# A change to a kernel

A Trainium2 kernel in raw Bass. Each change is traced through the code before it is run; then its result is given, and at the end why.

## The inputs

From the reference program:

~~~python
kernel_name = 'mk_decoder_postln_d1_seqx_r4_54f300'
~~~

The reference program's inputs, by name, type and shape:

~~~text
x: float32 [1, 2048, 256]
ctx_1024: float32 [1, 1601, 256]
L0_attn_wq: float32 [256, 256]
L0_attn_bq: float32 [256]
L0_attn_wk: float32 [256, 256]
L0_attn_bk: float32 [256]
L0_attn_wv: float32 [256, 256]
L0_attn_bv: float32 [256]
L0_attn_wo: float32 [256, 256]
L0_attn_bo: float32 [256]
L0_xattn_learnable_matrix: float32 [256, 256]
L0_ffn_shared_w1: float32 [1024, 256]
L0_ffn_shared_w2: float32 [256, 1024]
L0_ffn_experts_w1: float32 [8, 1024, 256]
L0_ffn_experts_w2: float32 [8, 256, 1024]
L0_ffn_gate_w: float32 [8, 256]
~~~

## The kernel

This version passes the check below. Parts that the changes do not touch are left out, as marked.

~~~python
import numpy as np
import concourse.bass as bass
from concourse import mybir
from contextlib import ExitStack
S = 2048
D = 256
H = 16
DH = D // H
CTX = 1601
HID = 1024
NE = 8
P = 128
DC = D // P
NT = S // P
QB = 512
NQ = S // QB
TPQ = QB // P
HC = HID // P
CT = (CTX + P - 1) // P
CLAST = CTX - (CT - 1) * P
EPS = 1e-5
NX = NE + 1
WE = 2 * DC * HID
WU = NX * WE // H
TB = 2
TW = TB * P
MAX_TILES = 2 * S // TW + NE - 1
NSLOT = MAX_TILES * TW
ROW = D + 4
BEST_SLOT, TOKEN, GATE, GATE_DIFF = range(D, ROW)
NEG = -1.0e30
WSCALE = 256.0
Q_HALF, K_HALF = (0, 0, 1), (0, 1, 0)
SLOTS = len(Q_HALF)
GROUP = P // 2
MROW = SLOTS * DH
MAX_ROWS = (MROW, GROUP + MROW)
MAX_DMAS = 16 * len(MAX_ROWS)
NSTACK = 4
QUADS = [(qb, 4 * k) for qb in range(NQ) for k in range(qb + 1)]
NQUAD = len(QUADS)
def cut_pieces():
    whole, share = [], {1: [], 2: []}
    for t in range(NT):
        for c in range(0, (t + 1) * P, QB):
            w = min(QB, (t + 1) * P - c)
            if w // P in share:
                share[w // P].append((t, c, w))
            else:
                whole.append(((t, c, w),))
    for quarters, found in share.items():
        per = TPQ // quarters
        whole += [tuple(found[i:i + per]) for i in range(0, len(found), per)]
    return whole
PIECES = cut_pieces()
WIDTH = [sum(w for _, _, w in piece) for piece in PIECES]
NPIECE = len(PIECES)
VW = 32
LAST_QUAD = [max(s for s, (b, _) in enumerate(QUADS) if b == qb) for qb in range(NQ)]
STACK_DMAS = 16 * 2 * 2 * SLOTS
NRING = 3
SCORE_TILES = ((0, 1), (2, 3))
DIAGONAL_TILES = ((0, 3), (1, 2))
EARLY_QUADS = tuple(range(6, NQUAD))
# ... lines 65 to 71 stand in the diff
    ((t, c, w),) = PIECES[n]
    return "n" if w < QB else "d" if c + w == (t + 1) * P else "w"
def deal_pieces():
    left = {}
    for n in range(NPIECE):
        left.setdefault(kind_of(n), []).append(n)
    dealt = [[[x if x in OTHERS else left[x].pop(0) for x in place] for place in places] for places in PLACES]
    assert not any(left.values())
    return dealt
DEALT = deal_pieces()
EARLY_PIECES = [x for s in EARLY_QUADS for place in DEALT[s] for x in place if x not in OTHERS]
def ring_of(h):
    def entry(s, x):
        kind, ahead = OTHERS[x] if x in OTHERS else ("piece", 2 if s in EARLY_QUADS else 1)
        return (kind, h + ahead, 0 if x in OTHERS else x)
    return [[[y for y in (entry(s, x) for x in place) if 0 <= y[1] < H] for place in places] for s, places in enumerate(DEALT)]
RING = [ring_of(h) for h in range(H)]
# ... lines 89 to 95 stand in the diff
FIRST_PIECES = [*range(NPIECE), *EARLY_PIECES]
def group_rows(group, rows):
    return slice(group * GROUP, group * GROUP + rows)
def hide_half(group, part):
    return 0 if group == part else 1
def form_piece(nc, bank, qstack, kstack, ident16, hide_keys, slot, n, group):
    at = 0
    for t, c, w in PIECES[n]:
        diagonal = c + w == (t + 1) * P
        rows = group_rows(group, MROW)
        mm = nc.tensor.matmul(bank[:, at:at + w], qstack[rows, slot, t * P:(t + 1) * P],
                              kstack[rows, slot, c:c + w], start=True, stop=not diagonal)
        at += w
        if diagonal:
            rows = group_rows(group, GROUP)
            for part, (a, b) in enumerate(((0, P), (GROUP, P))):
                copy = hide_half(group, part)
                mm = nc.tensor.matmul(bank[:, at - P + a:at - P + b], ident16[rows, copy], hide_keys[rows, copy, a:b],
                                      start=False, stop=part == 1)
    return mm
def reduce_piece(nc, X, ALU, bank, partial, n):
    found = partial[:].rearrange("p t b -> p (t b)")
    places = [t * NQ + c // QB for t, c, _ in PIECES[n]]
    step = places[1] - places[0] if len(places) > 1 else 1
    assert places == list(range(places[0], places[-1] + 1, step))
    return nc.vector.tensor_reduce(out=found[:, places[0]:places[-1] + 1:step],
                                   in_=bank[:, 0:WIDTH[n]].rearrange("p (k w) -> p k w", k=len(places)), axis=X, op=ALU.max)
def load_stack(sp, qstack, kstack, q_split, k_split, h, slot, signal):
    for group in range(2):
        for s in range(SLOTS):
            at = group * GROUP + s * DH
            for dst, src, half in ((qstack, q_split, Q_HALF[s]), (kstack, k_split, K_HALF[s])):
                sp.dma_start(dst[at:at + DH, slot, :], src[half, bass.ds(h * DH, DH), :]).then_inc(signal, 16)
def decoder_layer(nc, x, xT, ctx_n, ctxT, wq, wk, wv, wo, b_qk, bv, bo, lm, w_all, gT, out):
    f32, f16, bf16, u32 = mybir.dt.float32, mybir.dt.float16, mybir.dt.bfloat16, mybir.dt.uint32
    ALU = mybir.AluOpType
    ACT = mybir.ActivationFunctionType
    X = mybir.AxisListType.X
    q_split = nc.dram_tensor("q_split", (2, D, S), f16).ap()
    k_split = nc.dram_tensor("k_split", (2, D, S), f16).ap()
    w_split_d = nc.dram_tensor("w_split_d", (2, P, NX * WE), f16).ap()
    sorted_x = nc.dram_tensor("sorted_x", (NSLOT, ROW), f32).ap()
    by_token = nc.dram_tensor("by_token", (3 * S + NSLOT, D), f32).ap()
    whole = ExitStack()
    with whole:
        def keep(name, shape, dt):
            return whole.enter_context(nc.sbuf_tensor(name, shape, dt))
        rows = keep("rows", [P, NT, ROW], f32)
        res = rows[:, :, 0:D]
        mats = keep("mats", [P, 2 * DC * D], f32)
        wo_split = mats[:, 0:DC * D].bitcast(f16).rearrange("p (s c n) -> p s c n", s=2, c=DC)
        xm = mats[:, DC * D:].rearrange("p (c n) -> p c n", c=DC)
        gate_split = keep("gate_split", [P, 2, DC, NE], f16)
        ident32 = keep("ident32", [P, P], f32)
        eps_col = keep("eps_col", [P, 1], f32)
        slot_of = keep("slot_of", [P, 2, NT], u32)
        column_of = keep("column_of", [P, MAX_TILES], u32)
        with ExitStack() as two:
            attn = two.enter_context(nc.sbuf_tensor("attn", [P, NT, DH + D], f32))
            with ExitStack() as three:
                bo_rows = three.enter_context(nc.sbuf_tensor("bo_rows", [P, D], f32))
                values = three.enter_context(nc.sbuf_tensor("values", [P, H, NT, VW], f32))
                qstack = three.enter_context(nc.sbuf_tensor("qstack", [P, NSTACK, S], f16))
                kstack = three.enter_context(nc.sbuf_tensor("kstack", [P, NSTACK, S], f16))
                ident16 = three.enter_context(nc.sbuf_tensor("ident16", [P, 2, P], bf16))
                hide_keys = three.enter_context(nc.sbuf_tensor("hide_keys", [P, 2, P], bf16))
                partial = three.enter_context(nc.sbuf_tensor("partial", [P, NT, NQ], f32))
                neg_max = three.enter_context(nc.sbuf_tensor("neg_max", [P, NT], f32))
                max_row = three.enter_context(nc.sbuf_tensor("max_row", [NT, P], f16))
                hide_queries = three.enter_context(nc.sbuf_tensor("hide_queries", [P, 2, P], bf16))
                zeros16 = three.enter_context(nc.sbuf_tensor("zeros16", [P, P], bf16))
                ones16 = three.enter_context(nc.sbuf_tensor("ones16", [P, QB], bf16))
                fold = three.enter_context(nc.sbuf_tensor("fold", [P, VW], f32))
# ... lines 169 to 172 left out
                project(nc, f32, f16, ALU, ACT, x, xT, ctx_n, ctxT, wq, wk, wv, wo, b_qk, bv, bo, lm, gT,
                        q_split, k_split, res, wo_split, xm, gate_split, bo_rows, ident32, eps_col,
                        attn, values, qstack, kstack, ident16, hide_keys, partial, X, neg_max, max_row,
                        hide_queries, zeros16, ones16, fold, w_scale, no_token, stack_in, max_in)
                attend(nc, f32, f16, bf16, ALU, ACT, X, q_split, k_split, w_all, w_split_d, res, bo_rows, ident32,
                       attn, values, qstack, kstack, ident16, hide_keys, partial, neg_max, max_row,
                       hide_queries, zeros16, ones16, fold, w_scale, no_token, sorted_x, stack_in, max_in)
            weights = two.enter_context(nc.sbuf_tensor("weights", [P, 2, NX * WE], f16))
            finish(nc, f32, f16, u32, ALU, ACT, X, rows, res, attn, mats, wo_split, xm, gate_split, ident32, eps_col, w_split_d,
                   weights, slot_of, column_of, sorted_x, by_token, out)
def project(nc, f32, f16, ALU, ACT, x, xT, ctx_n, ctxT, wq, wk, wv, wo, b_qk, bv, bo, lm, gT,
            q_split, k_split, res, wo_split, xm, gate_split, bo_rows, ident32, eps_col,
            attn, values, qstack, kstack, ident16, hide_keys, partial, X, neg_max, max_row,
            hide_queries, zeros16, ones16, fold, w_scale, no_token, stack_in, max_in):
    es = ExitStack()
    with es:
        def sb(name, shape, dt):
            return es.enter_context(nc.sbuf_tensor(name, shape, dt))
        def sem(name):
            return es.enter_context(nc.semaphore(name))
# ... lines 193 to 205 left out
        qk32 = sb("qk32", [P, 2, QB], f32)
        qk16 = sb("qk16", [P, 4, 2, QB], f16)
        proj = [es.enter_context(nc.psum_tensor(f"proj{i}", [P, QB], f32)) for i in range(2)]
# ... lines 209 to 224 left out
        OTHERS = 4 * (NQ - 1) + 1
        block = es.enter_context(nc.Block())
        @block.sync
        def _(sp):
            for n, w in enumerate((wq, wk)):
                sp.dma_start(w_in[:, n], w.rearrange("(c p) n -> p c n", p=P)).then_inc(qk_w_in, 16)
            for q in range(NQ):
                cols = slice(q * QB, (q + 1) * QB)
                sp.dma_start(xT_sb[:, :, cols], xT[:, cols].rearrange("(c p) n -> p c n", p=P)).then_inc(xT_in[q], 16)
            for n, w in enumerate((wv, wo)):
                sp.dma_start(w_in[:, 2 + n], w.rearrange("(c p) n -> p c n", p=P)).then_inc(vo_w_in, 16)
            for q in range(NQ):
                for n in range(4):
                    sp.wait_ge(qk_lo, 4 * q + n + 1)
                    what, c = n // 2, n % 2
                    for half in range(2):
                        sp.dma_start((q_split, k_split)[what][half, c * P:(c + 1) * P, q * QB:(q + 1) * QB],
# ... lines 242 to 259 left out
        def _(act):
# ... lines 261 to 265 left out
            nc.scalar.activation(w_split[:, 0:2, 0], w_in[:, 0:2], ACT.Copy).then_inc(hi_done, 1)
            def first_half_x(q):
                cols = slice(q * QB, (q + 1) * QB)
                act.wait_ge(xT_in[q], 16)
                nc.scalar.activation(x_split[:, 0, :, cols], xT_sb[:, :, cols], ACT.Copy).then_inc(hi_done, 1)
            first_half_x(0)
            act.wait_ge(small_in, 16 * 4)
            nc.scalar.activation(bq_scaled[:], b_cols[:, 0], ACT.Copy, scale=0.25).then_inc(bias_scaled, 1)
            act.wait_ge(bias_scaled, 1)
            for g in range(4 * NQ):
                if g % 4 == 0 and g // 4 + 1 < NQ:
                    first_half_x(g // 4 + 1)
                if g == OTHERS:
                    act.wait_ge(vo_w_in, 16 * 2)
                    nc.scalar.activation(w_split[:, 2, 0], w_in[:, 2], ACT.Copy).then_inc(hi_done, 1)
                    nc.scalar.activation(wo_split[:, 0], w_in[:, 3], ACT.Copy).then_inc(hi_done, 1)
                    nc.scalar.activation(gate_split[:, 0], g_in[:], ACT.Copy).then_inc(hi_done, 1)
# ... lines 283 to 286 left out
                nc.scalar.activation(qk32[:, g % 2], proj[g % 2][:], ACT.Identity,
                                     bias=bq_scaled[:, c:c + 1] if what == 0 else b_cols[:, 1, c:c + 1],
                                     scale=DH ** -0.5 if what == 0 else 1.0).then_inc(qk_copied, 1)
# ... lines 290 to 294 left out
        def _(pool):
# ... lines 296 to 304 left out
            nc.gpsimd.memset(values[:, :, :, DH:VW], 0.0).then_inc(pool_zeroed, 1)
# ... lines 306 to 319 left out
            nc.gpsimd.memset(values[:, :, :, DH:DH + 1], 1.0).then_inc(pool_done, 1)
# ... lines 321 to 328 left out
            nc.gpsimd.memset(fold[:], 0.0).then_inc(fold_set, 1)
            for r in range(P // VW):
                pool.wait_ge(fold_set, 1 + r)
                nc.gpsimd.affine_select(out=fold[:], in_=fold[:], compare_op=ALU.not_equal, fill=1.0,
# ... lines 333 to 340 left out
        def _(dve):
# ... lines 342 to 344 left out
            def second_half_x(q):
                cols = slice(q * QB, (q + 1) * QB)
# ... lines 347 to 366 left out
            for t in range(NT):
                dve.wait_ge(v_ready, t + 1)
                nc.vector.tensor_tensor(values[:, :, t, 0:DH], vps[t % 2][:].rearrange("p (h d) -> p h d", d=DH),
                                        bv_rows[:].rearrange("p (h d) -> p h d", d=DH), ALU.add).then_inc(v_done, 1)
# ... lines 371 to 384 left out
        def _(pe):
            products = [(0, 0), (0, 1), (1, 0)]
            for g in range(4 * NQ):
# ... lines 388 to 392 left out
                for k in range(DC):
                    for a, b in products:
                        mm = nc.tensor.matmul(proj[g % 2][:], w_split[:, what, a, k, c * P:(c + 1) * P],
                                              x_split[:, b, k, q * QB:(q + 1) * QB], start=(n == 0), stop=(n == 5))
                        n += 1
                mm.then_inc(qk_ready, 1)
            pe.wait_ge(split_done, 2 + NQ)
            early = 0
            def next_piece():
                nonlocal early
                if early < len(FIRST_PIECES):
                    slot = early // NPIECE
                    if early == NPIECE:
                        pe.wait_ge(stack_in[1], STACK_DMAS)
                    if early == 0:
                        pe.wait_ge(stack_in[0], STACK_DMAS)
                        pe.wait_ge(pool_done, 6)
                        pe.wait_ge(swapped, 16 * 2 * 3)
                    if early < 2:
                        pe.wait_ge(qk_copied, 4 * NQ)
                    else:
                        pe.wait_ge(piece_done, early - 1)
                    form_piece(nc, proj[early % 2], qstack, kstack, ident16, hide_keys, slot,
                               FIRST_PIECES[early], early % 2).then_inc(piece_ready, 1)
                    early += 1
            for t in range(NT):
                if t >= 2:
                    pe.wait_ge(v_done, t - 1)
                n = 0
                for k in range(DC):
                    for a, b in products:
                        mm = nc.tensor.matmul(vps[t % 2][:], x_split[:, a, k, t * P:(t + 1) * P],
                                              w_split[:, 2, b, k], start=(n == 0), stop=(n == 5))
                        n += 1
                mm.then_inc(v_ready, 1)
                if t >= VFIRST:
                    next_piece()
            pe.wait_ge(ctx_in, 16 * 5)
            for t in range(CT):
                n = P if t < CT - 1 else CLAST
                if t >= 2:
                    pe.wait_ge(t_done, t - 1)
                for k in range(DC):
                    mm = nc.tensor.matmul(tps[t % 2][0:n], ctxT_sb[:, k, t * P:t * P + n], lm_sb[:, k],
                                          start=(k == 0), stop=(k == DC - 1))
                mm.then_inc(t_ready, 1)
                next_piece()
            turn_at = NPIECE - early + 2
            assert turn_at < DC * CT
            for c in range(DC):
                for t in range(CT):
                    n = P if t < CT - 1 else CLAST
                    pe.wait_ge(t_done, t + 1)
                    mm = nc.tensor.matmul(mps[:, c], t_act[0:n, t, c * P:(c + 1) * P], ctx_sb[0:n, t],
                                          start=(t == 0), stop=(t == CT - 1))
                    if c * CT + t == turn_at:
                        pe.wait_ge(first_max_found, 1)
                        nc.tensor.transpose(tps[0][0:NT, 0:P], neg_max[:], ident32[:]).then_inc(first_max_turned, 1)
                    next_piece()
            mm.then_inc(m_ready, 1)
            while early < len(FIRST_PIECES):
                next_piece()
def attend(nc, f32, f16, bf16, ALU, ACT, X, q_split, k_split, w_all, w_split_d, res, bo_rows, ident32, attn, values,
           qstack, kstack, ident16, hide_keys, partial, neg_max, max_row, hide_queries, zeros16, ones16, fold, w_scale,
           no_token, sorted_x, stack_in, max_in):
    es = ExitStack()
    with es:
        def sb(name, shape, dt):
            return es.enter_context(nc.sbuf_tensor(name, shape, dt))
        def sem(name):
            return es.enter_context(nc.semaphore(name))
# ... lines 464 to 469 stand in the diff
        scores = [es.enter_context(nc.psum_tensor(f"scores{i}", [P, 2 * QB], f32)) for i in range(2)]
        ring = [es.enter_context(nc.psum_tensor(f"ring{i}", [P, QB], f32)) for i in range(NRING)]
        acc = es.enter_context(nc.psum_tensor("acc", [P, QB], f32))
        scores_ready, exp_done = sem("scores_ready"), sem("exp_done")
# ... lines 474 to 480 stand in the diff
        w_scaled, w_hi, w_lo, biased = sem("w_scaled"), sem("w_hi"), sem("w_lo"), sem("biased")
# ... lines 482 to 487 stand in the diff
            qb, k0 = QUADS[s]
            if k0 != qb * TPQ:
                return [[(j, j % 2 * QB, QB) for j in half] for half in SCORE_TILES]
            return [[(j, QB - (QB - P * j) if (j, n) == (1, 0) else n * QB, QB - P * j) for n, j in enumerate(half)]
                    for half in DIAGONAL_TILES]
        def span(s, half):
            tiles = halves_of(s)[half]
            first = tiles[0][1]
            assert first + tiles[0][2] == tiles[1][1]
            return first, tiles[0][2] + tiles[1][2]
        block = es.enter_context(nc.Block())
        @block.sync
        def _(sp):
            def load_weights(h):
                if h >= 2:
                    sp.wait_ge(w_lo, h - 1)
                sp.dma_start(w_in[:, h % 2], w_all[:, h * WU:(h + 1) * WU]).then_inc(w_loaded[h % 2], 16)
            for h in range(2):
                load_weights(h)
            sp.dma_start(sorted_x.rearrange("(t p) d -> p t d", p=P),
                         no_token[:].broadcast_to([P, NSLOT // P, ROW])).then_inc(rows_stored, 16)
            for h in range(H):
                if h + 1 < H:
                    sp.wait_ge(ring_done, TAKEN[ENTRY_AT["max", h + 1, 0]])
                    for row in MAX_ROWS:
                        sp.dma_start(qstack[row:row + 1, (h + 1) % NSTACK, :], max_row[:, :]).then_inc(max_in, 16)
                if h + NSTACK < H:
                    sp.wait_ge(scores_ready, 4 * NQUAD * (h + 1))
                    load_stack(sp, qstack, kstack, q_split, k_split, h + NSTACK, h % NSTACK, stack_in[h % NSTACK])
                sp.wait_ge(w_lo, h + 1)
                sp.dma_start(w_split_d[:, :, h * WU:(h + 1) * WU].rearrange("a p w -> p a w"),
                             w_out[:, h % 2]).then_inc(w_stored[h % 2], 16)
                if h + 2 < H:
                    load_weights(h + 2)
            for parity in range(2):
                sp.wait_ge(w_stored[parity], 16 * (H // 2))
# ... lines 524 to 529 stand in the diff
                pool.wait_ge(w_loaded[h % 2], h // 2 * 16 + 16)
                nc.gpsimd.tensor_tensor(w_in[:, h % 2], w_in[:, h % 2], w_scale[:].broadcast_to([P, WU]),
                                        ALU.mult).then_inc(w_scaled, 1)
                pool.wait_ge(w_scaled, h + 1)
                nc.gpsimd.tensor_copy(w_out[:, h % 2, 0], w_in[:, h % 2]).then_inc(w_hi, 1)
                pool.wait_ge(w_hi, h + 1)
                nc.gpsimd.tensor_tensor(w_out[:, h % 2, 1], w_in[:, h % 2], w_out[:, h % 2, 0],
                                        ALU.subtract).then_inc(w_lo, 1)
                if h == 1:
                    for g in range(NQ):
                        tiles = slice(g * TPQ, (g + 1) * TPQ)
# ... lines 541 to 546 stand in the diff
            def exps(h, s):
                quad = h * NQUAD + s
                for half in range(2):
                    first, w = span(s, half)
                    act.wait_ge(scores_ready, 2 * (2 * quad + half + 1))
                    if half == 0 and quad >= 2:
                        act.wait_ge(pv_done, quad - 1)
                    at = half * 2 * QB + first
                    nc.scalar.activation(probs[:, s % 2, at:at + w], scores[half][:, first:first + w],
                                         ACT.Exp).then_inc(exp_done, 1)
            def copy_acc(h, qb):
                act.wait_ge(pv_done, h * NQUAD + LAST_QUAD[qb] + 1)
                nc.scalar.activation(acc_sb[:, h % 2, qb], acc[:], ACT.Copy).then_inc(acc_copied, 1)
            def copy_folded(h):
                e = ENTRY_AT["fold", h, 0]
                act.wait_ge(ring_ready, e + 1)
# ... lines 563 to 568 stand in the diff
                    if s == 0 and h > 0:
                        copy_acc(h - 1, NQ - 1)
                    for qb in range(NQ - 1):
                        if s == LAST_QUAD[qb] + 1:
# ... lines 573 to 580 stand in the diff
                qb, k0 = QUADS[s]
                quad, slot = h * NQUAD + s, h % NSTACK
                if quad >= 1:
                    pe.wait_ge(exp_done, 2 * (quad - 1) + half + 1)
                diagonal = k0 == qb * TPQ
                for group, (j, at, w) in enumerate(halves_of(s)[half]):
                    kt = k0 + j
                    used = group_rows(group, MROW + 1)
                    mm = nc.tensor.matmul(scores[half][:, at:at + w], kstack[used, slot, kt * P:(kt + 1) * P],
                                          qstack[used, slot, (qb + 1) * QB - w:(qb + 1) * QB],
                                          start=True, stop=not diagonal)
                    if not diagonal:
                        mm.then_inc(scores_ready, 1)
                if diagonal:
                    for part, b in enumerate((GROUP, P)):
                        for group, (j, at, w) in enumerate(halves_of(s)[half]):
                            copy, used = hide_half(group, part), group_rows(group, GROUP)
                            mm = nc.tensor.matmul(scores[half][:, at:at + b], ident16[used, copy],
                                                  hide_queries[used, copy, 0:b], start=False, stop=part == 1)
                            if part == 1:
                                mm.then_inc(scores_ready, 1)
            def weigh(h, s):
                qb, k0 = QUADS[s]
                pe.wait_ge(exp_done, 2 * (h * NQUAD + s) + 2)
                first, last = k0 == 0, s == LAST_QUAD[qb]
                if first and h * NQ + qb > 0:
                    pe.wait_ge(acc_copied, h * NQ + qb)
                if qb == 0:
                    for j in range(1, TPQ):
                        nc.tensor.matmul(acc[VW * j:VW * (j + 1), 0:P * j], zeros16[:, 0:VW], ones16[:, 0:P * j],
                                         start=True, stop=True)
                for j, at, w in sorted((j, half * 2 * QB + at, w) for half in range(2) for j, at, w in halves_of(s)[half]):
                    mm = nc.tensor.matmul(acc[VW * j:VW * (j + 1), QB - w:QB], values[:, h, k0 + j],
                                          probs[:, s % 2, at:at + w], start=first, stop=last)
                mm.then_inc(pv_done, 1)
            def fold_sums(bank, h):
                pe.wait_ge(acc_copied, (h + 1) * NQ)
                for b in range(NQ):
                    mm = nc.tensor.matmul(bank[VW * b:VW * (b + 1), :], fold[:], acc_sb[:, h % 2, b],
                                          start=True, stop=True)
                return mm
            def turn_sums(bank, h):
                pe.wait_ge(fold_copied, h + 1)
                for t in range(TPQ):
                    mm = nc.tensor.transpose(bank[:, t * P:(t + 1) * P], folded[:, t * P:(t + 1) * P], ident32[:])
                return mm
            given = [0, 0]
            def through_ring(items):
                for item in items:
                    kind, g, n = item
                    e = ENTRY_AT[item]
                    bank = ring[e % NRING]
                    if e >= NRING:
                        wait_taken(pe, e - NRING)
                    if kind == "piece":
                        group = given.index(min(given))
                        given[group] += WIDTH[n]
                        mm = form_piece(nc, bank, qstack, kstack, ident16, hide_keys, g % NSTACK, n, group)
                    elif kind == "max":
                        pe.wait_ge(max_found, g)
                        mm = nc.tensor.transpose(bank[0:NT, 0:P], neg_max[:], ident32[:])
                    elif kind == "fold":
                        mm = fold_sums(bank, g)
                    else:
                        mm = turn_sums(bank, g)
                    mm.then_inc(ring_ready, 1)
            for h in range(H):
                pe.wait_ge(max_in, h * MAX_DMAS + MAX_DMAS)
                for s in range(NQUAD):
                    ahead = h + (2 if s in EARLY_QUADS else 1)
                    if ahead < H and s in (0, EARLY_QUADS[0]):
                        pe.wait_ge(stack_in[ahead % NSTACK], (ahead // NSTACK + 1) * STACK_DMAS)
                    for half in range(2):
                        scores_half(h, s, half)
                        given[:] = [w for _, _, w in halves_of(s)[half]]
                        through_ring(RING[h][s][half])
                    if h * NQUAD + s > 0:
                        weigh(*divmod(h * NQUAD + s - 1, NQUAD))
                    through_ring(RING[h][s][2])
            weigh(H - 1, NQUAD - 1)
# ... lines 661 to 676 stand in the diff
                    reduce_piece(nc, X, ALU, bank, partial, n).then_inc(ring_done, 1)
                    if e == LAST_PIECE[g]:
                        dve.wait_ge(ring_done, TAKEN[e])
# ... lines 680 to 690 stand in the diff
def finish(nc, f32, f16, u32, ALU, ACT, X, rows, res, attn, mats, wo_split, xm, gate_split, ident32, eps_col, w_split_d,
           weights, slot_of, column_of, sorted_x, by_token, out):
    es = ExitStack()
    with es:
        def sb(name, shape, dt):
            return es.enter_context(nc.sbuf_tensor(name, shape, dt))
        def sem(name):
            return es.enter_context(nc.semaphore(name))
        HEAD = 6
        R0, R1 = HEAD, HEAD + MAX_TILES
        NALL = S // TW + MAX_TILES
        HB = QB // TW
        NB = HC // HB
        NG = 4
        NC = S // TW
        HELD = TPQ // TB
        EARLY = NT - TPQ
        BY_POOL = 3
        NI = 3 * NQ
        NM = 2 * NQ
        PADT = NT // 2
        PADE = NE // 2
        work = sb("work", [P, 2 * 2 * DC * QB], f32)
        yT32 = work[:, 0:2 * DC * QB].rearrange("p (i c n) -> p i c n", i=2, c=DC)
        yT = [yT32[:, i].rearrange("p c n -> p (c n)").bitcast(f16).rearrange("p (s c n) -> p s c n", s=2, c=DC)
              for i in range(2)]
        summed = work[:, 2 * DC * QB:].rearrange("p (i t d) -> p i t d", i=2, t=TPQ)
        stats = sb("stats", [P, 2, TPQ, 6], f32)
        mean_var = sb("mean_var", [P, 2, TPQ, 2], f32)
        sd = sb("sd", [P, 2, TPQ], f32)
        rstd = sb("rstd", [P, 2, TPQ], f32)
        shift = sb("shift", [P, 2, TPQ], f32)
        heads = attn[:].rearrange("p t d -> p (t d)")
        def region(first, *shape):
            names = "abcd"[:len(shape)]
            return heads[:, first:first + int(np.prod(shape))].rearrange(
                f"p ({' '.join(names)}) -> p {' '.join(names)}", **dict(zip(names[1:], shape[1:])))
        returned = region(0, NG, 2, TB, D)
        held = region(0, HELD * TB, D)
        XR, YR = 2 * NG * TB * D // 2, 2 * NG * TB * D // 2 + 2 * TB * ROW
        x_rows = region(XR, 2, TB, ROW)
        y_rows = region(YR, 2, TB, D)
        at = HELD * TB * D
        logits = region(at, NT, NE)
        key = region(at + NT * NE, NT, NE)
        hot = region(at + 2 * NT * NE, 2, NT, NE)
        picked = region(at + 4 * NT * NE, NT, NE)
        scan = [region(at + 5 * NT * NE + i * (PADT + NT) * NE, PADT + NT, NE) for i in range(2)]
        at = YR
        rest = region(at, NT, NE)
        above = region(at, NE, NT)
        place = region(at + NT * NE, NT, NE)
        chosen = region(at + 2 * NT * NE, 2, NT, NE)
        best = sb("best", [P, 2, NT, 1], f32)
        first = sb("first", [P, NT, 1], f32)
        gap = sb("gap", [P, NT, 1], f32)
        gap_exp = sb("gap_exp", [P, NT, 1], f32)
        den = sb("den", [P, NT, 1], f32)
        before = sb("before", [P, P], f32)
        ones = sb("ones", [P, P], f32)
        downward = sb("downward", [P, 1, NE], f32)
        thresholds = sb("thresholds", [P, 1, NT], f32)
        tile_no = sb("tile_no", [P, MAX_TILES, 1], f32)
        own_slot = sb("own_slot", [P, MAX_TILES, TB], f32)
        second = sb("second", [P, 2, TB], f32)
        goal = sb("goal", [P, 2, TB], f32)
        behind = sb("behind", [P, 2, TB], f32)
        extra = sb("extra", [P, 2, TB], f32)
        gate = sb("gate", [P, 2, TB, 1], f32)
# ... lines 760 to 765 left out
        hid32 = sb("hid32", [P, 2, QB], f32)
# ... lines 767 to 772 left out
        tps = [es.enter_context(nc.psum_tensor(f"turned{i}", [P, DC, QB], f32)) for i in range(2)]
# ... lines 774 to 782 left out
        turned, hi_done, lo_done = sem("turned"), sem("hi_done"), sem("lo_done")
# ... lines 784 to 806 left out
        def in_turn(engine, step, first, last, ahead=0):
# ... lines 808 to 810 left out
            with engine.Fori(0, pairs) as k:
# ... lines 812 to 818 left out
        def _(sp):
# ... lines 820 to 847 left out
            def save(g):
                tiles = slice(g * TPQ, (g + 1) * TPQ)
                sp.dma_start(out[g * QB:(g + 1) * QB, :].rearrange("(t p) d -> p t d", p=P), res[:, tiles]).then_inc(stored, 16)
# ... lines 851 to 860 left out
        def _(pool):
# ... lines 862 to 869 left out
            pool.wait_ge(turned, NQ)
# ... lines 871 to 896 left out
            for t in range(EARLY - BY_POOL, EARLY):
                nc.gpsimd.tensor_scalar(res[:, t], res[:, t], f_mean_var[:, t, 0:1], f_rstd[:, t:t + 1],
                                        ALU.subtract, ALU.mult).then_inc(pool_final, 1)
        @block.scalar
        def _(act):
            def hi(n):
                act.wait_ge(turned, n + 1)
                if n >= 2:
                    act.wait_ge(product, n - 1)
                nc.scalar.activation(yT32[:, n % 2] if n // NQ == 1 else yT[n % 2][:, 0], tps[n % 2][:],
                                     ACT.Copy).then_inc(hi_done, 1)
            def normalise(n):
                g = n % NQ
                act.wait_ge(aggr_done, TPQ * (n + 1))
                if n >= 2:
                    act.wait_ge(rstd_done, n - 1)
                nc.scalar.activation(sd[:, n % 2], mean_var[:, n % 2, :, 1], ACT.Sqrt, bias=eps_col[:]).then_inc(sd_done, 1)
                act.wait_ge(shift_done, n + 1)
                for t in range(TPQ):
                    ln = nc.scalar.activation(res[:, g * TPQ + t], summed[:, n % 2, t], ACT.Identity,
                                              bias=shift[:, n % 2, t:t + 1], scale=rstd[:, n % 2, t:t + 1])
                ln.then_inc(ln_done, 1)
            hi(0)
            hi(1)
            for n in range(NI):
                if n + 2 < NI:
                    hi(n + 2)
                if n < NM:
                    normalise(n)
            act.wait_ge(ln_done, NM)
            def first_half_x(n, parity):
# ... lines 928 to 930 left out
                nc.scalar.activation(xT[:, parity, 0], f_tps[parity], ACT.Copy).then_inc(x_hi, 1)
            def activate(n, parity):
                for b in range(NB):
# ... lines 934 to 940 left out
                    nc.scalar.activation(hid[:, parity, 0, b * HB:(b + 1) * HB], hid32[:, b % 2].rearrange("p (j n) -> p j n", n=TW),
                                         ACT.Copy).then_inc(hid_hi, 1)
# ... lines 943 to 969 left out
        def _(pe):
# ... lines 971 to 975 left out
            def turn_item(n):
# ... lines 977 to 981 left out
                for c in range(DC):
                    for t in range(TPQ):
                        tile = g * TPQ + t
                        src = attn[:, tile, DH + c * P:DH + (c + 1) * P] if step == 0 else res[:, tile, c * P:(c + 1) * P]
                        mm = nc.tensor.transpose(tps[n % 2][:, c, t * P:(t + 1) * P], src, ident32[:])
                mm.then_inc(turned, 1)
# ... lines 988 to 1018 left out
            def turn(n, parity):
# ... lines 1020 to 1064 left out
            def step(n, parity):
# ... lines 1066 to 1070 left out
                if not isinstance(n, int) or n + 2 < NALL:
                    turn(n + 2, parity)
# ... lines 1073 to 1076 left out
            turn(0, 0)
            turn(1, 1)
# ... lines 1079 to 1083 left out
        def _(dve):
# ... lines 1085 to 1104 left out
            def find_scale(n):
# ... lines 1106 to 1108 left out
                nc.vector.scalar_tensor_tensor(out=shift[:, n % 2], in0=mean_var[:, n % 2, :, 0], scalar=-1.0,
                                               in1=rstd[:, n % 2], op0=ALU.mult, op1=ALU.mult).then_inc(shift_done, 1)
            def choose():
# ... lines 1112 to 1119 left out
                for r, found in enumerate((logits, rest)):
                    if r == 1:
                        then(nc.vector.scalar_tensor_tensor(out=rest, in0=hot[:, 0], scalar=NEG, in1=logits,
                                                            op0=ALU.mult, op1=ALU.add))
                    then(nc.vector.tensor_reduce(out=best[:, r], in_=found, axis=X, op=ALU.max))
                    then(nc.vector.tensor_tensor(key, found, best[:, r].broadcast_to([P, NT, NE]), ALU.is_equal))
                    then(nc.vector.tensor_tensor(key, key, downward[:].broadcast_to([P, NT, NE]), ALU.mult))
                    then(nc.vector.tensor_reduce(out=first[:], in_=key, axis=X, op=ALU.max))
                    then(nc.vector.tensor_tensor(hot[:, r], key, first[:].broadcast_to([P, NT, NE]), ALU.is_equal))
# ... lines 1129 to 1136 left out
            def place_tokens():
                dve.wait_ge(counts_ready, 1)
                nc.vector.tensor_tensor(above, total.broadcast_to([P, NE, NT]), thresholds[:].broadcast_to([P, NE, NT]),
# ... lines 1140 to 1149 left out
                nc.vector.scalar_tensor_tensor(out=place, in0=first_tile.broadcast_to([P, NT, NE]), scalar=float(TW),
                                               in1=rank, op0=ALU.mult, op1=ALU.add).then_inc(place_step, 1)
                dve.wait_ge(place_step, 6)
                for r in range(2):
                    nc.vector.tensor_tensor(chosen[:, r], hot[:, r], place, ALU.mult).then_inc(place_step, 1)
# ... lines 1155 to 1161 left out
            def find_columns():
                end_tile = tscan[1][:, PADE:].rearrange("p (o e) -> p o e", o=1)
                nc.vector.tensor_tensor(past[:], tile_no[:].broadcast_to([P, MAX_TILES, NE]),
                                        end_tile.broadcast_to([P, MAX_TILES, NE]), ALU.is_ge).then_inc(columns_step, 1)
# ... lines 1166 to 1168 left out
                nc.vector.tensor_scalar(column_of[:], expert_of[:], NE - 1.0, float(WE), ALU.min, ALU.mult).then_inc(columns_ready, 1)
            def find_gates():
                dve.wait_ge(gap_exp_done, 1)
                nc.vector.tensor_scalar(den[:], gap_exp[:], 1.0, WSCALE, ALU.add, ALU.mult).then_inc(gates_step, 1)
# ... lines 1173 to 1175 left out
                nc.vector.tensor_tensor(den[:], rows[:, :, GATE:GATE + 1], gap_exp[:], ALU.mult).then_inc(gates_step, 1)
# ... lines 1177 to 1201 left out
            def find_rows(n, parity):
# ... lines 1203 to 1209 left out
                nc.vector.scalar_tensor_tensor(out=goal[:, parity], in0=second[:, parity], scalar=float(S),
                                               in1=x_rows[:, parity, :, TOKEN], op0=ALU.mult, op1=ALU.add).then_inc(found_step, 1)
                dve.wait_ge(found_step, steps + 2)
                nc.vector.scalar_tensor_tensor(out=behind[:, parity], in0=goal[:, parity], scalar=2.0 * S,
                                               in1=own_slot[:, bass.ds(n - R0, 1)].rearrange("p o t -> p (o t)"),
                                               op0=ALU.is_ge, op1=ALU.mult).then_inc(found_step, 1)
                dve.wait_ge(found_step, steps + 3)
                nc.vector.tensor_tensor(dest[:, parity], goal[:, parity], behind[:, parity], ALU.add).then_inc(found_step, 1)
                nc.vector.tensor_tensor(extra[:, parity], second[:, parity], x_rows[:, parity, :, GATE_DIFF],
                                        ALU.mult).then_inc(found_step, 1)
# ... lines 1220 to 1222 left out
            def take(n, parity):
                t = shared(n)
                dve.wait_ge(y_ready, n + 1)
                if t is None:
                    dve.wait_ge(found_step, (n - R0) * 6 + 6)
                    nc.vector.tensor_tensor(y_rows[:, parity], yps[parity], gate[:, parity].broadcast_to([P, TB, D]),
                                            ALU.mult).then_inc(y_done, 1)
                    return
                tiles = slice(t * TB, (t + 1) * TB)
                if t < HELD:
                    nc.vector.tensor_scalar(held[:, tiles], yps[parity], 1.0 / WSCALE, None, ALU.mult).then_inc(y_done, 1)
# ... lines 1234 to 1236 left out
                nc.vector.scalar_tensor_tensor(out=res[:, tiles], in0=yps[parity], scalar=1.0 / WSCALE, in1=res[:, tiles],
                                               op0=ALU.mult, op1=ALU.add).then_inc(y_done, 1)
# ... lines 1239 to 1243 left out
            def combine(c):
                tiles = slice(c * TB, (c + 1) * TB)
# ... lines 1246 to 1250 left out
                nc.vector.tensor_tensor(res[:, tiles], res[:, tiles], returned[:, c % NG, 0], ALU.add).then_inc(combined, 1)
# ... lines 1252 to 1257 left out
            def last_scale(part, first_tile, last_tile):
                tiles = slice(first_tile, last_tile)
                dve.wait_ge(f_sd_done, part)
                nc.vector.reciprocal(f_rstd[:, tiles], f_sd[:, tiles]).then_inc(f_rstd_done, 1)
                dve.wait_ge(f_rstd_done, part)
                nc.vector.scalar_tensor_tensor(out=f_shift[:, tiles], in0=f_mean_var[:, tiles, 0], scalar=-1.0,
                                               in1=f_rstd[:, tiles], op0=ALU.mult, op1=ALU.mult).then_inc(f_shift_done, 1)
# ... lines 1265 to 1302 left out
            for t in range(EARLY + TPQ // 2, NT):
                nc.vector.tensor_scalar(res[:, t], res[:, t], f_mean_var[:, t, 0:1], f_rstd[:, t:t + 1],
                                        ALU.subtract, ALU.mult).then_inc(dve_final, 1)
def kernel(**inputs):
# ... lines 1307 to 1330 left out
    args = {k: nc.dram_tensor(k, v.shape, mybir.dt.from_np(v.dtype), kind="ExternalInput").ap() for k, v in arrays.items()}
    out = nc.dram_tensor("out", (S, D), mybir.dt.float32, kind="ExternalOutput").ap()
# ... lines 1333 to 1335 left out
~~~

## The check

Each version is built for the chip and then run in the instruction-level simulator with its race detector on. The run must end, and the outputs must be finite and agree with the reference within bounds. A version can fail by a data race, a semaphore race, a deadlock, NaN or inf, wrong values, a read of memory that it has not written, or a refusal by the build. The simulator fills memory that was never written with NaN and refuses most reads of bytes that still belong to an earlier tile. The race detector takes semaphore waits and drains, with what follows from them, as order. Queue order serves between TensorE's matmuls and transposes, except in the row-tile case below; on another engine it does not order a compute instruction's write after an earlier compute instruction's read, whatever the distance. It also counts as data races, when nothing orders them, two engines on one PSUM bank and 32-partition quadrant, reads included; two matmuls from different row tiles of one tiling mode into one bank and quadrant; and two Pool instructions in which different Q7 cores both read or both write the same 16 partitions, the cores being counted from each operand's start partition. A wait on an engine's compute instruction covers its earlier compute instructions. Most reads of SBUF or PSUM bytes last written under another tensor's name are refused, padding included.

## Change 1, to the kernel above

~~~diff
--- before.py
+++ after.py
@@ -65,7 +65,7 @@
 PLACES = (("", "wd", ""), ("ww", "w", "nw"), ("", "ww", ""), ("dw", "w", "w"), ("", "ww", "Fwp"),
           ("", "wn", ""), ("ww", "d", ""), ("ww", "n", "w"), ("qMT", "wd", "nw"), ("", "ww", "wp"))
 OTHERS = {"M": ("max", 1), "F": ("fold", -1), "T": ("turn", -1)}
-(FOLD_AT,) = [s for s, places in enumerate(PLACES) if "F" in "".join(places)]
+FOLD_AT, TURN_AT = (["".join(places).count(x) for places in PLACES].index(1) for x in "FT")
 def kind_of(n):
     if len(PIECES[n]) > 1:
         return {2: "p", 4: "q"}[len(PIECES[n])]
@@ -89,7 +89,8 @@
 RING_END = [("fold", H - 1, 0), ("turn", H - 1, 0)]
 ENTRIES = [x for quads in RING for places in quads for place in places for x in place] + RING_END
 ENTRY_AT = {x: e for e, x in enumerate(ENTRIES)}
-TAKEN = [sum(x[0] != "fold" for x in ENTRIES[0:e + 1]) for e in range(len(ENTRIES))]
+TAKEN = [sum(x[0] in ("piece", "max") for x in ENTRIES[0:e + 1]) for e in range(len(ENTRIES))]
+TURNS = [sum(x[0] == "turn" for x in ENTRIES[0:e + 1]) for e in range(len(ENTRIES))]
 FOLDS = [sum(x[0] == "fold" for x in ENTRIES[0:e + 1]) for e in range(len(ENTRIES))]
 LAST_PIECE = {g: e for e, (kind, g, _) in enumerate(ENTRIES) if kind == "piece"}
 VFIRST = NT - 5
@@ -464,6 +465,7 @@
         probs = sb("probs", [P, 2, TPQ * QB], f32)
         acc_sb = sb("acc_sb", [P, 2, NQ, QB], f32)
         folded = sb("folded", [P, QB], f32)
+        turned_sb = sb("turned_sb", [P, QB], f32)
         inv = sb("inv", [P, 2, TPQ, NQ, 1], f32)
         w_in = sb("a_w_in", [P, 2, WU], f32)
         w_out = sb("a_w_out", [P, 2, 2, WU], f16)
@@ -474,7 +476,7 @@
         ring_ready, ring_done, fold_copied = sem("ring_ready"), sem("ring_done"), sem("fold_copied")
         max_found = sem("max_found")
         pv_done, acc_copied = sem("pv_done"), sem("acc_copied")
-        inv_ready = sem("inv_ready")
+        turn_copied, inv_ready, normalised = sem("turn_copied"), sem("inv_ready"), sem("normalised")
         w_loaded = [sem(f"w_loaded{n}") for n in range(2)]
         w_stored = [sem(f"w_stored{n}") for n in range(2)]
         rows_stored = sem("rows_stored")
@@ -482,6 +484,8 @@
         def wait_taken(engine, e):
             if ENTRIES[e][0] == "fold":
                 engine.wait_ge(fold_copied, FOLDS[e])
+            elif ENTRIES[e][0] == "turn":
+                engine.wait_ge(turn_copied, TURNS[e])
             else:
                 engine.wait_ge(ring_done, TAKEN[e])
         def halves_of(s):
@@ -524,6 +528,12 @@
             sp.wait_ge(rows_stored, 16)
         @block.gpsimd
         def _(pool):
+            def normalise(h):
+                turned = turned_sb[:].rearrange("p (t b v) -> p t b v", t=TPQ, b=NQ)
+                tiles = attn[:].rearrange("p (b t) d -> p t b d", t=TPQ)
+                pool.wait_ge(inv_ready, h + 1)
+                nc.gpsimd.tensor_tensor(tiles[:, :, :, (h + 1) * DH:(h + 2) * DH], turned[:, :, :, 0:DH],
+                                        inv[:, h % 2].broadcast_to([P, TPQ, NQ, DH]), ALU.mult).then_inc(normalised, 1)
             for h in range(H):
                 if h >= 2:
                     pool.wait_ge(w_stored[h % 2], h // 2 * 16)
@@ -541,6 +551,9 @@
                         nc.gpsimd.tensor_tensor(res[:, tiles], res[:, tiles],
                                                 bo_rows[:].rearrange("p (o d) -> p o d", o=1).broadcast_to([P, TPQ, D]),
                                                 ALU.add).then_inc(biased, 1)
+                if h > 0:
+                    normalise(h - 1)
+            normalise(H - 1)
             pool.wait_ge(biased, NQ)
         @block.scalar
         def _(act):
@@ -563,6 +576,12 @@
                 if h > 0:
                     act.wait_ge(ring_ready, ENTRY_AT["turn", h - 1, 0] + 1)
                 nc.scalar.activation(folded[:], ring[e % NRING][:], ACT.Copy).then_inc(fold_copied, 1)
+            def copy_turned(h):
+                e = ENTRY_AT["turn", h, 0]
+                act.wait_ge(ring_ready, e + 1)
+                if h > 0:
+                    act.wait_ge(normalised, h)
+                nc.scalar.activation(turned_sb[:], ring[e % NRING][:], ACT.Copy).then_inc(turn_copied, 1)
             for h in range(H):
                 for s in range(NQUAD):
                     exps(h, s)
@@ -573,8 +592,11 @@
                             copy_acc(h, qb)
                     if h > 0 and s == FOLD_AT:
                         copy_folded(h - 1)
+                    if h > 0 and s == TURN_AT:
+                        copy_turned(h - 1)
             copy_acc(H - 1, NQ - 1)
             copy_folded(H - 1)
+            copy_turned(H - 1)
         @block.tensor
         def _(pe):
             def scores_half(h, s, half):
@@ -661,16 +683,16 @@
             through_ring(RING_END)
         @block.vector
         def _(dve):
-            def normalise(bank, h):
-                turned = bank[:].rearrange("p (t b v) -> p t b v", t=TPQ, b=NQ)
-                tiles = attn[:].rearrange("p (b t) d -> p t b d", t=TPQ)
+            def invert(h):
+                turned = turned_sb[:].rearrange("p (t b v) -> p t b v", t=TPQ, b=NQ)
+                dve.wait_ge(turn_copied, h + 1)
                 nc.vector.reciprocal(inv[:, h % 2], turned[:, :, :, DH:DH + 1]).then_inc(inv_ready, 1)
-                dve.wait_ge(inv_ready, h + 1)
-                nc.vector.tensor_tensor(tiles[:, :, :, (h + 1) * DH:(h + 2) * DH], turned[:, :, :, 0:DH],
-                                        inv[:, h % 2].broadcast_to([P, TPQ, NQ, DH]), ALU.mult).then_inc(ring_done, 1)
+            turns = [x for x in ENTRIES if x[0] == "turn"]
             for e, (kind, g, n) in enumerate(ENTRIES):
                 bank = ring[e % NRING]
-                if kind == "fold":
+                if e >= 5 and ENTRIES[e - 5] in turns:
+                    invert(turns.pop(0)[1])
+                if kind in ("fold", "turn"):
                     continue
                 dve.wait_ge(ring_ready, e + 1)
                 if kind == "piece":
@@ -680,11 +702,11 @@
                         nc.vector.tensor_reduce(out=neg_max[:], in_=partial[:], axis=X, op=ALU.max,
                                                 negate=True).then_inc(max_found, 1)
                         dve.wait_ge(max_found, g)
-                elif kind == "max":
+                else:
                     dve.wait_ge(max_in, g * MAX_DMAS)
                     nc.vector.tensor_copy(max_row[:], bank[0:NT, 0:P]).then_inc(ring_done, 1)
-                else:
-                    normalise(bank, g)
+            for _, h, _ in turns:
+                invert(h)
 def address_first(engine, address):
     if not isinstance(address, int):
         engine.to_reg(address)
~~~

### Trace

1. The hunks, in order.
- Constants: `FOLD_AT, TURN_AT` from `PLACES`.
- `TAKEN` counts only pieces and maxima; `TURNS` is new.
- SBUF `turned_sb` [128, 512] f32 is new.
- Semaphores `turn_copied` and `normalised` are new; `inv_ready` stays.
- `wait_taken` gets a turn branch.
- Pool gets `normalise`, called once per head, one head late, and once after the loop.
- ScalarE gets `copy_turned`, at quad TURN_AT and at the end.
- VectorE keeps only the reciprocal (`invert`), five ring entries after the turn, with leftovers after the loop.

2. Constants. "F" stands only in quad 4 and "T" only in quad 8, so the count lists give index(1) = 4 and 8. A head's entries by quad are 2, 5, 2, 4, 5, 2, 3, 4, 7, 4 = 38, less M, F and T = 35. `cut_pieces` gives 28 of width 512, 4 of 384, 1 of quarters and 2 of halves = 35. They agree.

3. Space. Bytes per partition: kept tensors about 21,536; attn 17,408; the third stack about 71,000 (values 32,768, both stacks 32,768, the rest small). Attend has probs 16,384, acc_sb 16,384, folded 2,048, turned_sb 2,048, inv 128, w_in 18,432 and w_out 18,432 = 73,856. The total is near 184,000, and the Trainium skill's SBUF page gives about 208 KiB usable. PSUM is unchanged: 4 + 3 + 1 = 8 banks.

4. Do the ring_done counts still match? VectorE increments `ring_done` at `reduce_piece(...).then_inc(ring_done, 1)` and `tensor_copy(max_row...)`, once each, in entry order. `TAKEN` sums exactly kinds "piece" and "max". SP's wait on `TAKEN[ENTRY_AT["max", h + 1, 0]]` and VectorE's `TAKEN[e]` at LAST_PIECE follow the same count. A turn no longer contributes to either side, and no wait for a turn goes through `ring_done`, since `wait_taken` has its own branch. Closed.

5. Ring bank reuse. Turn h sits at entry e in bank e % 3. The entry e + 3 makes the PE wait for `turn_copied >= TURNS[e]`. The first turn (h = 0, in head 1) has TURNS = 1, the middle turn 7 has 8, and the last has 16. `copy_turned(h)` raises the semaphore to h + 1. ScalarE reads bank e % 3 after `ring_ready >= e + 1`, while VectorE skips that entry and touches other banks. Each ring tensor is exactly 2 KiB, so there is no two-engine meeting in a bank.

6. Can the PE wait at e + 3 deadlock against ScalarE? In quad 8 place 0 is q, M, T; place 1 is w, d; place 2 is n, w. So e + 3 is n in place 2, after both score halves of quad 8 and after `weigh` of quad 7. ScalarE reaches `copy_turned` after `exps(h, 8)`, which needs those scores and `pv_done >= quad - 1`, the weigh of quad 6, issued during quad 7. All of this precedes place 2. T itself needs `fold_copied`, which ScalarE gives at quad 4. No accumulator copy falls at quad 8 (they fall at 0, 1, 3, 6). Closed.

7. `copy_turned(h)` also waits for `normalised >= h`, that is Pool's normalise(h-1). That runs in Pool iteration h, after the weight work of h. The weight work needs the load of h, issued at the end of SP iteration h-2, and the store of h-2. SP iteration h-2 needs max h-1 taken, Pool weights h-2 and, at most, scores of head h-2. `copy_turned(h)` stands in head h+1, so these lie well behind. Normalise(h-1) also needs `invert(h-1)`.

8. When is `invert` reached? Turn h-1 is in head h, quad 8; e + 5 is the first entry of quad 9. VectorE arrives there after handling e + 1 to e + 4. Entry e + 3 needs only the ScalarE copy; e + 4 needs e + 1 taken by VectorE. `invert` then waits for `turn_copied`, which step 6 shows arrives without help from this point of VectorE. No cycle.

9. The tail. Head 14 has no pieces in quads 6 to 9 (g would be 16), so its end is max 15, turn 13. Head 15 gives fold 14, turn 14, then RING_END fold 15, turn 15. With N entries: max 15 at N-6, turn 13 at N-5, then N-4 to N-1. The trigger for turn 13 would be entry N, so turns 13, 14 and 15 all remain in the list.

10. Does this late inversion hang? After max 15, VectorE skips the rest and runs `invert(13)`, needing `turn_copied >= 14`, given in head 14, quad 8, whose own wait is normalised >= 13 (normalise(12), inverted in head 13). `copy_turned(14)` in head 15 needs normalise(13), which needs invert(13), already free. Then `copy_turned(15)` needs normalise(14), after invert(14). PE fold 15 (N-2) waits for turn 13 copied; turn 15 (N-1) waits for fold 14 copied and `fold_copied >= 16`. Max 15 itself waits for `max_in` of SP iteration 13. SP iteration 13 needs Pool weights 13, behind normalise(11) only. SP iteration 15 needs weights 15, behind normalise(13), likewise free. It ends.

11. Hazards on `turned_sb`. ScalarE's write of h waits for normalise(h-1). That Pool instruction waited for `inv_ready >= h`, so the VectorE read of h-1 also lies before the write. The reads of h: VectorE after `turn_copied >= h + 1`, Pool after `inv_ready >= h + 1`, which follows from it. The whole [128, 512] is written first under this name.

12. Hazards on `inv[:, h % 2]`. VectorE writes slot h % 2 while Pool may have read it in normalise(h-2). `invert(h)` follows `copy_turned(h)`, which followed normalise(h-1) and so also h-2. Ordered. The removed self-wait on `inv_ready` protected only VectorE's own multiply, which is gone.

13. Semaphore races. `turn_copied` is raised by ScalarE only, `normalised` by Pool only, `inv_ready` by VectorE only, each by 1 in order. No wait can be met by a mixture.

14. Is the Pool operation legal? Its operands are attn, turned_sb and inv, all SBUF. The Trainium skill's PSUM page bars GpSimd from PSUM, and that is why the ScalarE copy exists. The pattern has three free dims (4, 4, 16) beside the partitions, f32, with the broadcast on the last dim. Every operand starts at partition 0, so each Q7 core stays in its own 16 partitions. Its neighbours in the loop touch w_in, w_out or res, disjoint from attn.

15. Values. A transposed 128-column block is b × 32 + v, so `(t b v)` is unchanged in `turned_sb`; column DH holds the sum. The head's columns (h+1)·16 to (h+2)·16 of attn are distinct per head and all 16 are written.

16. Is the last Pool write to attn ordered before `finish` reads it? `pool.wait_ge(biased, NQ)` does not cover normalise(15), since `biased` came at head 1. The Block closes after it. Previously VectorE's last multiply into attn likewise ended the block with its `ring_done` increment unawaited. That ordering therefore rests on the block's end, which is applied to each engine; its code is not printed. This stays the small remaining uncertainty.

17. Weighing. No fault is found. The riskiest access is ScalarE's rewrite of `turned_sb` against its readers on two engines, closed by `act.wait_ge(normalised, h)`; the tail, where three inversions fall after the loop, closes by step 10. The forecast is that the version passes.

Verdict before the run: it passes the check (chance of passing: 90 in 100).

### Result

The version passed the check. It also gave the right result on a Trainium2 chip.

## Why change 1 passed

A near version deadlocked:

~~~text
DeadlockException: Deadlock detected!
simulate(): machine quiescent with 24 timeline(s) still parked — deadlock:
  Core 0: PL waits for DVE, DVE waits for ACT, ACT waits for PL.
  The program has branches, so an instruction said to be still to come may never run.
  Core 0: PL is stuck at I-1481 (TensorTensor, kernel.py:535): inv_ready (Sem151) is 13 and must be >= 14. DVE I-7864 (Reciprocal, kernel.py:689) would add 1, but DVE is stuck at it.
  Core 0: DVE is stuck at I-7864 (Reciprocal, kernel.py:689): turn_copied (Sem150) is 14 and must be >= 16. ACT I-2502 (Activation, kernel.py:584) would add 1, but ACT is stuck at it; 1 more instruction would add to it.
[cut]
~~~

From that version to this one:

~~~diff
--- before.py
+++ after.py
@@ -688,8 +688,9 @@
                 dve.wait_ge(turn_copied, h + 1)
                 nc.vector.reciprocal(inv[:, h % 2], turned[:, :, :, DH:DH + 1]).then_inc(inv_ready, 1)
+            turns = [x for x in ENTRIES if x[0] == "turn"]
             for e, (kind, g, n) in enumerate(ENTRIES):
                 bank = ring[e % NRING]
-                if e >= 5 and ENTRIES[e - 5][0] == "turn":
-                    invert(ENTRIES[e - 5][1])
+                if e >= 5 and ENTRIES[e - 5] in turns:
+                    invert(turns.pop(0)[1])
                 if kind in ("fold", "turn"):
                     continue
@@ -705,5 +706,6 @@
                     dve.wait_ge(max_in, g * MAX_DMAS)
                     nc.vector.tensor_copy(max_row[:], bank[0:NT, 0:P]).then_inc(ring_done, 1)
-            invert(H - 1)
+            for _, h, _ in turns:
+                invert(h)
 def address_first(engine, address):
     if not isinstance(address, int):
~~~

With the inversion delayed by five ring entries, the tail is the weak place. In head 14 the pieces of `EARLY_QUADS` drop out because g would be 16. The list of N entries therefore ends with max 15 at N-6, turn 13 at N-5, then fold 14, turn 14, fold 15 and turn 15. The trigger for turn 13 would be entry N, which does not exist. `for _, h, _ in turns:` with `invert(h)` inverts 13, 14 and 15 in order.

The near version ended with `invert(H - 1)` alone, so inversions 13 and 14 were never issued. Its message shows this:
- Pool has `inv_ready` 13 and needs 14, for `normalise(13)`.
- VectorE waits at the Reciprocal for `turn_copied` 16, which is head 15, and it stands at 14.
- ScalarE waits on Pool; the counts put it at `copy_turned(14)`, held by `act.wait_ge(normalised, h)`.

In the passing version `invert(13)` needs only 14 copies, which are already made. `normalise(13)` then frees `copy_turned(14)`, and the same steps free head 15.

The rule comes from the code: each copy waits for the previous head's multiply, so no head's inversion may be skipped. The message confirms it.

The trace in hindsight. The forecast was right. Steps 9 and 10 decided it: they place turn 13 at N-5, find its trigger at the missing entry N, and follow inversions 13, 14 and 15 through the final loop. The recount gives 38 entries per full head, 35 pieces, and e + 5 as the first entry of quad 9, all as written. Step 16 rested on unprinted block-end code; the pass settles that doubt for the simulator, and the correct chip result is consistent with it.

To carry over. When work is delayed by a fixed number of list entries, write out the last entries of the shortened final rounds and check that the drain after the loop issues every pending item, in order, before any wait that needs a later one.
